# A change to a kernel

A Trainium2 kernel in raw Bass. Each change is traced through the code before it is run; then its result is given, and at the end why.

## The inputs

From the reference program:

~~~python
kernel_name = 'mk_seq_preln_d1_jaxref_r8_98e748'
_drawn_inputs = setup_inputs
def setup_inputs(seed: int=0):
    np.random.seed(seed)
    _w = jnp.asarray
    def _L0_attn_setup():
        import jax, jax.numpy as jnp
        import numpy as np
        FEATS = 128
        HEAD = 16
        HEAD_DIM = FEATS // HEAD
        EPS = 1e-12
        def _l2norm(t):
            n = jnp.sqrt(jnp.sum(t * t, axis=-1, keepdims=True))
            return t / jnp.maximum(n, EPS)
        key = jax.random.key(seed)
        ks = jax.random.split(key, 10)
        s = 0.02
        inp = {'x': jax.random.normal(ks[0], (4, 256, FEATS), dtype=jnp.float32), 'Wq': jax.random.normal(ks[1], (FEATS, FEATS), dtype=jnp.float32) * s, 'bq': jnp.zeros((FEATS,), dtype=jnp.float32), 'Wk': jax.random.normal(ks[2], (FEATS, FEATS), dtype=jnp.float32) * s, 'bk': jnp.zeros((FEATS,), dtype=jnp.float32), 'Wv': jax.random.normal(ks[3], (FEATS, FEATS), dtype=jnp.float32) * s, 'bv': jnp.zeros((FEATS,), dtype=jnp.float32), 'Wo': jax.random.normal(ks[4], (FEATS, FEATS), dtype=jnp.float32) * s, 'bo': jnp.zeros((FEATS,), dtype=jnp.float32), 'm': jnp.full((HEAD,), 0.5, dtype=jnp.float32)}
        return inp
    _L0_attn_in = _L0_attn_setup()
    def _L0_ffn_setup():
        import jax, jax.numpy as jnp
        import numpy as np
        B, S, H, E, K = (4, 256, 128, 8, 2)
        F = 4 * H
        key = jax.random.key(seed)
        ks = jax.random.split(key, 6)
        s_h = 1.0 / np.sqrt(H)
        s_f = 1.0 / np.sqrt(F)
        return {'x': jax.random.normal(ks[0], (B, S, H), dtype=jnp.float32), 'Wg': jax.random.uniform(ks[1], (E, H), minval=-s_h, maxval=s_h, dtype=jnp.float32), 'w1': jax.random.uniform(ks[2], (E, H, F), minval=-s_h, maxval=s_h, dtype=jnp.float32), 'b1': jax.random.uniform(ks[3], (E, F), minval=-s_h, maxval=s_h, dtype=jnp.float32), 'w2': jax.random.uniform(ks[4], (E, F, H), minval=-s_f, maxval=s_f, dtype=jnp.float32), 'b2': jax.random.uniform(ks[5], (E, H), minval=-s_f, maxval=s_f, dtype=jnp.float32)}
    _L0_ffn_in = _L0_ffn_setup()
    _d = {'L0_attn_x': _L0_attn_in['x'], 'L0_attn_Wq': _L0_attn_in['Wq'], 'L0_attn_bq': _L0_attn_in['bq'], 'L0_attn_Wk': _L0_attn_in['Wk'], 'L0_attn_bk': _L0_attn_in['bk'], 'L0_attn_Wv': _L0_attn_in['Wv'], 'L0_attn_bv': _L0_attn_in['bv'], 'L0_attn_Wo': _L0_attn_in['Wo'], 'L0_attn_bo': _L0_attn_in['bo'], 'L0_attn_m': _L0_attn_in['m'], 'L0_ffn_Wg': _L0_ffn_in['Wg'], 'L0_ffn_w1': _L0_ffn_in['w1'], 'L0_ffn_b1': _L0_ffn_in['b1'], 'L0_ffn_w2': _L0_ffn_in['w2'], 'L0_ffn_b2': _L0_ffn_in['b2']}
    _x0 = _d['L0_attn_x']
    _d['L0_attn_x'] = jax.random.normal(jax.random.fold_in(jax.random.key(seed), 1), (16, 256, 128), dtype=_x0.dtype)
    del _x0
    return _d
def setup_inputs(seed=0):
    import zlib
    import numpy as np
    out = dict(_drawn_inputs(seed))
    spreads = {'L0_attn_bq': (0.0, 0.597),
     'L0_attn_bk': (0.0, 0.298),
     'L0_attn_bv': (0.0, 0.297),
     'L0_attn_bo': (0.0, 0.1),
     'L0_attn_m': (0.5, 0.6)}
    factors = {'L0_attn_Wk': 3.393, 'L0_attn_Wv': 3.557, 'L0_ffn_b1': 8.0, 'L0_ffn_b2': 6.768}
    for name, (base, spread) in spreads.items():
        noise = np.random.default_rng([zlib.crc32(name.encode()), seed]).standard_normal(out[name].shape)
        drawn = base * np.exp(spread * noise) if base else spread * noise
        out[name] = jnp.asarray(drawn.astype(out[name].dtype))
    for name, factor in factors.items():
        out[name] = (out[name] * factor).astype(out[name].dtype)
    return out
~~~

## The kernel

This version passes the check below. Parts that the changes do not touch are left out, as marked.

~~~python
from contextlib import ExitStack
import numpy as np
import concourse.bass as bass
from concourse import mybir
P = 128
F32 = mybir.dt.float32
F32R = mybir.dt.float32r
BF16 = mybir.dt.bfloat16
I32 = mybir.dt.int32
ALU = mybir.AluOpType
ACT = mybir.ActivationFunctionType
AX = mybir.AxisListType.X
LN_EPS = 1e-5
L2_EPS = 1e-12
def moe_block(nc, x, Wq, bq, Wk, bk, Wv, bv, Wo, bo, m, Wg, w1, b1, w2, b2, out, xs, ys):
    NB, S, D = x.shape
    HEADS = m.shape[0]
    HD = D // HEADS
    E, _, F = w1.shape
    FC = F // P
    K = 2
    T = NB * S
    NT = T // P
    G = 4
    NG = NT // G
    BG = G * P // S
    TB = S // P
    R = 2
    SLOT = R * P
    REGION = T + SLOT
    ROW = D + 1
    NS = K * T // SLOT + E - 1
    ESH = (E - 1).bit_length()
    U = 8
    NR = (NS + 1) // U
    V = 11
    NREST = NS - E
    SENT_OUT = K * T
    AHEAD = 3
    EARLY = NG - 2
    SCATTERED = 16 * G * K
    assert D == P and (NS + 1) % U == 0 and U * ESH <= 24 and NG % 2 == 0 and NG >= 4 and E == NG and E == U
    x_v = x.rearrange("b (p u) f -> p b (u f)", p=P)
    out_v = out.rearrange("b (p u) f -> p b (u f)", p=P)
    ys_v = ys.rearrange("(b p u k) f -> p b (u k f)", p=P, u=TB, k=K)
    with ExitStack() as ctx:
        def sb(name, shape, dt=F32):
            return ctx.enter_context(nc.sbuf_tensor(name, shape, dt))
        def pb(name, shape, dt=F32):
            return ctx.enter_context(nc.psum_tensor(name, shape, dt))
        def sem(name):
            return ctx.enter_context(nc.semaphore(name))
        xin = sb("xin", [P, NT, D])
        x2 = sb("x2", [P, NT, D])
        w1s = sb("w1s", [P, E, F])
# ... lines 56 to 77 left out
        ones = sb("ones", [P, P], BF16)
# ... lines 79 to 123 left out
        spos = sb("spos", [P, G, K, E])
        slot = sb("slot", [P, 2, G, K], I32)
        cnt = sb("cnt", [1, E])
        cnti = sb("cnti", [1, E], I32)
        tilesi = sb("tilesi", [1, E], I32)
        tiles = sb("tiles", [1, E])
        tend = sb("tend", [1, E])
        tinc = sb("tinc", [1, E])
        esum = sb("esum", [1, NREST])
        rsum = sb("rsum", [1, NREST])
        etabf = sb("etabf", [1, NR * U])
        powers = sb("powers", [1, U])
        eshift = sb("eshift", [1, NR, U])
        epack = sb("epack", [1, NR], I32)
        least = sb("least", [1, 2])
        go = sb("go", [1, 1], I32)
        spare = xin[:].rearrange("p t d -> p (t d)")
        past = spare[0:1, 0:NREST * E].rearrange("p (s e) -> p s e", e=E)
        pinc = spare[0:1, NS * E:(NS + NREST) * E].rearrange("p (s e) -> p s e", e=E)
        dlog = spare[:, 2 * NS * E:2 * NS * E + NT * E].rearrange("p (t e) -> p t e", e=E)
        rtab = sb("rtab", [1, NREST], I32)
        etab = sb("etab", [1, NREST], I32)
        ptab = sb("ptab", [1, E], I32)
        onee = sb("onee", [1, E])
        esm = sb("esm", [P, NT])
        gate = sb("gate", [P, K, NT])
        ring = spare[:, 1024:]
        xt = [ring[:, j * R * ROW:(j + 1) * R * ROW].rearrange("p (a f) -> p a f", a=R) for j in range(V)]
        xTh = sb("xTh", [P, 2, SLOT], F32R)
        xTl = sb("xTl", [P, 2, SLOT], F32R)
        hThl = sb("hThl", [P, 2, 2, FC, SLOT], F32R)
# ... lines 155 to 160 left out
        y = [t[:, j * R * D:(j + 1) * R * D].rearrange("p (a d) -> p a d", a=R)
             for t, k in zip(spent, (2 * U * P // (R * D), U * P // (R * D))) for j in range(k)]
        assert len(y) >= V
        B = 4
        yback = w1s[:].rearrange("p e f -> p (e f)").rearrange("p (r g k d) -> p r g k d", r=B, k=K, g=G)
# ... lines 166 to 169 left out
        psQ = pb("psQ", [P, 512])
# ... lines 171 to 200 left out
        s_st = sem("s_st")
# ... lines 202 to 208 left out
        s_xn = sem("s_xn")
# ... lines 210 to 225 left out
        s_gm = sem("s_gm")
        s_psO = sem("s_psO")
        s_xb = sem("s_xb")
        s_x2 = sem("s_x2")
        s_psU = sem("s_psU")
        s_ux = sem("s_ux")
        s_u2 = sem("s_u2")
        s_u = sem("s_u")
        s_best = sem("s_best")
        s_bidx = sem("s_bidx")
        s_bf = sem("s_bf")
        s_sel = sem("s_sel")
        s_mask = sem("s_mask")
        s_msum = sem("s_msum")
        s_row = sem("s_row")
        s_free = sem("s_free")
        s_psW = sem("s_psW")
        s_b1 = sem("s_b1")
        s_stage = [sem(f"s_stage{i}") for i in range(2)]
        s_w1h = sem("s_w1h")
        s_w1l = sem("s_w1l")
        s_psPos = sem("s_psPos")
        s_seen = sem("s_seen")
        s_pos = sem("s_pos")
        s_sp = sem("s_sp")
        s_slot = sem("s_slot")
        s_scat = [sem(f"s_scat{i}") for i in range(2)]
        s_go = sem("s_go")
        s_cnt = sem("s_cnt")
        s_tb = sem("s_tb")
        s_ptab = sem("s_ptab")
# ... lines 257 to 281 left out
        block = ctx.enter_context(nc.Block())
        def after(eng, s, v):
            if not isinstance(v, int) or v > 0:
                eng.wait_ge(s, v)
        STEPS = range(-2, NG + 4)
        def group(g):
            return 0 <= g < NG
        def norm(n):
            a, b = group(n + 2), group(n - 1)
            return (0 if a else G, 2 * G if b else G, n + 3) if a or b else None
        def experts(eng, i):
            v = eng.value_load(epack[0:1, i:i + 1], min_val=0, max_val=E ** U - 1)
            return {i * U + j: (v >> (j * ESH)) & (E - 1) for j in range(U) if i * U + j < NS}
        def tiles_of(t, g):
            return t[:, bass.ds(g * G, G)]
        @block.sync
        def _(sp):
            def vector(v):
                return v.rearrange("(a f) -> a f", a=1)
# ... lines 301 to 306 left out
            sp.dma_start(wog[:, 0:D], Wo).then_inc(s_ea, 16)
            sp.dma_start(brow[0:1, 2 * D:3 * D], vector(bv)).then_inc(s_ea, 16)
            sp.dma_start(wv[:], Wv).then_inc(s_wa, 16)
            sp.dma_start(bocol[:], bo.rearrange("(f a) -> f a", a=1)).then_inc(s_bo, 16)
            sp.dma_start(bobc[:], bo.partition_broadcast(P)).then_inc(s_bo, 16)
            sp.dma_start(xin_v[:, BG:2 * BG], x_v[:, BG:2 * BG]).then_inc(s_xin[1], 16)
            sp.wait_ge(s_ea, 16 * 5)
            sp.wait_ge(s_wa, 16 * 3)
            sp.wait_ge(s_bo, 16 * 2)
            sp.dma_start(xin_v[:, 2 * BG:NB], x_v[:, 2 * BG:NB]).then_inc(s_xin[2], 16)
            sp.dma_start(b1s[:], b1.rearrange("e (c p) -> (e c) p", p=P)).then_inc(s_wb, 16)
            sp.dma_start(w1s[:], w1.rearrange("e d f -> d e f")).then_inc(s_wb, 16)
            sp.dma_start(w2s[:].rearrange("p e (c d) -> p e c d", c=FC),
                         w2.rearrange("e (c p) d -> p e c d", p=P)).then_inc(s_w2, 16)
            sp.dma_start(b2bc[:], b2.partition_broadcast(P)).then_inc(s_b2, 16)
            sp.sem_inc(s_free, 2)
            for n in range(NG - 2):
                sp.wait_ge(s_scat[n % 2], (n // 2 + 1) * (16 * G * K))
                sp.sem_inc(s_free, 1)
            sp.wait_ge(s_go, 3)
            arrived = sp.value_load(go[0:1, 0:1], min_val=(NG // 2 - 1) * SCATTERED, max_val=NG // 2 * SCATTERED)
            sp.wait_ge(s_b1, 1)
            for p in range(2):
                sp.wait_ge(s_scat[p], arrived)
            def load(s, r):
                v = s % V
                after(sp, s_back[v], 16 * R * (s // V))
                sp.dma_start(xt[v], xs[bass.ds(r, SLOT), :].rearrange("(p a) f -> p a f", a=R)).then_inc(s_xt[v], 16)
            for s in range(E):
                load(s, s * REGION)
            sp.wait_ge(s_pad, 16 * 2 * R)
            sp.wait_ge(s_ptab, 1)
            for e in range(E):
                r = sp.value_load(ptab[0:1, e:e + 1], min_val=0, max_val=E * REGION - SLOT)
                sp.dma_start(xs[bass.ds(r, SLOT), :], xs[E * REGION:E * REGION + SLOT, :]).then_inc(s_pad2, 16)
            def region_row(s):
                return sp.value_load(rtab[0:1, s - E:s - E + 1], min_val=0, max_val=E * REGION)
            def weights(s):
                e = sp.value_load(etab[0:1, s - E:s - E + 1], min_val=0, max_val=E - 1)
                sp.wait_ge(s_psH, 2 * (s - 1))
                sp.dma_start(stage_v[:, s % 2:s % 2 + 1], w1hl_v[:, bass.ds(e, 1), :, :]).then_inc(s_stage[s % 2], 16)
            sp.wait_ge(s_tab, 1)
            weights(E)
            first = [region_row(E + j) for j in range(2)]
            sp.wait_ge(s_pad2, 16 * E)
            for p in range(2):
                sp.wait_ge(s_scat[p], NG // 2 * SCATTERED)
            for s in range(E, NS):
                load(s, first[s - E] if s - E < len(first) else region_row(s))
                if s - AHEAD > E:
                    weights(s - AHEAD)
            for s in range(NS - AHEAD, NS):
                weights(s)
            for v in range(V):
                sp.wait_ge(s_back[v], 16 * R * ((NS - 1 - v) // V + 1))
            for c in range(NG):
                if c >= B:
                    sp.wait_ge(s_o, c - B + 1)
                sp.dma_start(yback[:, c % B].rearrange("p (b u) k d -> p b (u k d)", u=TB),
                             ys_v[:, c * BG:(c + 1) * BG]).then_inc(s_yb[c % B], 16)
            sp.wait_ge(s_out, 16 * NG)
        @block.gpsimd
        def _(pool):
            pool.memset(ident[:], 0.0)
            pool.memset(negmean[:], -1.0 / D)
            pool.memset(onerow[:], 1.0 / D)
            pool.memset(eps[:], LN_EPS)
            pool.memset(headmask[:], 1.0)
            pool.memset(tri[:], 1.0)
            pool.memset(padrow[:], 0.0)
            pool.memset(ones[:], 1.0)
            pool.memset(onee[:], 1.0)
            pool.memset(etabf[:], 0.0)
            for j in range(U):
                pool.memset(powers[0:1, j:j + 1], float(E ** j))
            pool.memset(seen[:], 0.0).then_inc(s_zero, 1)
            pool.wait_ge(s_zero, 1)
# ... lines 384 to 401 left out
            for c in range(3):
# ... lines 403 to 405 left out
                for q in range(t0, t0 + n, G):
                    pool.tensor_tensor(x2[:, q:q + G, :], xin[:, q:q + G, :],
                                       bobc[:].unsqueeze(1).to_broadcast([P, G, D]), ALU.add).then_inc(s_xb, 1)
            xs_bound = pool.to_reg(E * REGION - 1)
            ys_bound = pool.to_reg(K * T - 1)
            pool.wait_ge(s_pad, 16 * 2 * R)
            for g in range(NG):
# ... lines 413 to 415 left out
                for j in range(G):
                    for k in range(K):
                        pool.indirect_dma_start(
                            out=xs, out_offset=bass.IndirectOffsetOnAxis(ap=slot[:, p, j, k:k + 1], axis=0),
                            in_=row[:, p, j, k, :], in_offset=None,
                            bounds_check=xs_bound, oob_is_err=False
                        ).then_inc(s_scat[p], 16)
            for s in range(NS):
                v = s % V
# ... lines 425 to 431 left out
        def _(pe):
            def centred(dst, src, bias):
                mm = pe.matmul(dst, negmean[:], src, start=True, stop=bias is None)
                if bias is not None:
                    mm = pe.matmul(dst, onerow[:], bias, start=False, stop=True)
                return mm
            pe.wait_ge(s_zero, 2)
            pe.wait_ge(s_const, 2)
            pe.wait_ge(s_ea, 16 * 5)
            pe.transpose(psQ[:, 0:E], wgrow[:], ident[0:E, 0:E]).then_inc(s_pw, 1)
            pe.transpose(psX[:, 0:D], wog[:, 0:D], ident[:]).then_inc(s_pw, 1)
            pe.wait_ge(s_wa, 16 * 3)
            centred(psQK[:, 0:2 * D], wqk[:], brow[0:1, 0:2 * D]).then_inc(s_pw, 1)
            centred(psO[:, 0:D], wv[:], brow[0:1, 2 * D:3 * D]).then_inc(s_pw, 1)
            pe.wait_ge(s_ws, 1)
            centred(psG[:, 0:E], wgT[:], None).then_inc(s_pw, 1)
            pe.wait_ge(s_w, 3)
            pe.wait_ge(s_ws, 3)
            pe.matmul(psKV[:, 0:E], woT[:], wgT[:], start=True, stop=True)
            pe.matmul(psKV[:, E:2 * E], borep[:], wgT[:], start=True, stop=True).then_inc(s_pw, 1)
            def turn_x(g):
                if group(g):
                    after(pe, s_qT, g - 1)
                    if g == 0:
                        pe.wait_ge(s_ws, 2)
                    pe.wait_ge(s_xn, g + 1)
                    for j in range(G):
                        mm = pe.transpose(psX[:, j * P:(j + 1) * P], xn[:, g % 2, j, :], ident[:])
                    mm.then_inc(s_psX, 1)
            def project(g):
                if group(g):
                    pe.wait_ge(s_xnT, g + 1)
                    if g == 0:
                        pe.wait_ge(s_w, 3)
                    after(pe, s_qk, g)
                    for j in range(G):
                        mm = pe.matmul(psQK[:, j * 2 * D:(j + 1) * 2 * D], xnT[:, j, :], wqk[:], start=True, stop=True)
                    mm.then_inc(s_psQK, 1)
            def share_of_x(g):
                if group(g):
                    pe.wait_ge(s_xnT, g + 1)
                    after(pe, s_gm, g)
                    after(pe, s_pos, g - 1)
                    for j in range(G):
                        mm = pe.matmul(psUX[:, j, :], xnT[:, j, :], wgT[:], start=True, stop=True)
                    mm.then_inc(s_psU, 1)
            def keys_of_x(g):
                if group(g):
                    pe.wait_ge(s_qk, g + 1)
                    after(pe, s_mt, g)
                    for b in range(BG):
                        for t in range(TB):
                            mm = pe.matmul(psXK[:, b * D:(b + 1) * D], xn[:, g % 2, b * TB + t, :],
                                           qk[:, g % 2, b * TB + t, D:2 * D], start=t == 0, stop=t == TB - 1)
                    mm.then_inc(s_psXK, 1)
            def turn_q(g):
                if group(g):
                    pe.wait_ge(s_qk, g + 1)
                    after(pe, s_qT, g)
                    pe.wait_ge(s_xnT, min(g + 2, NG))
                    for j in range(G):
                        mm = pe.transpose(psX[:, j * P:(j + 1) * P], qk[:, g % 2, j, 0:D], ident[:])
                    mm.then_inc(s_psQ, 1)
            def values(g):
                if group(g):
                    pe.wait_ge(s_xk, g + 1)
                    pe.matmul(psMT, wv[:], xk[:], start=True, stop=True).then_inc(s_psMT, 1)
            def out_weights(g):
                if group(g):
                    pe.wait_ge(s_mt, g + 1)
                    pe.wait_ge(s_ux, g + 1)
                    for b in range(BG):
                        mm = pe.matmul(psGM[:, b, :], mt[:, b * D:(b + 1) * D], wog[:], start=True, stop=True)
                    mm.then_inc(s_psGM, 1)
            def attend(g):
                if group(g):
                    pe.wait_ge(s_qT, g + 1)
                    pe.wait_ge(s_gm, g + 1)
                    after(pe, s_x2, g)
                    for j in range(G):
                        mm = pe.matmul(psO4[:, j // 2, j % 2, :], qT[:, j, :], gm[:, j // TB, :], start=True, stop=True)
                    mm.then_inc(s_psO, 1)
            def places(g):
                if group(g):
                    pe.wait_ge(s_mask, g + 1)
                    after(pe, s_seen, g)
                    after(pe, s_pos, g)
                    pe.wait_ge(s_gm, min(g + 2, NG))
                    if g == EARLY:
                        pe.matmul(psCnt, ones[:, 0:1], seen[:], start=True, stop=True)
                    pe.matmul(psPos, tri[:], mask[:], start=True, stop=False)
                    for j in range(G - 1):
                        pe.matmul(psPos[:, j + 1:G, :], ones[:], mask[:, j:j + 1, :].to_broadcast([P, G - 1 - j, E]),
                                  start=False, stop=False)
                    pe.matmul(psPos, ones[:], seen[:].unsqueeze(1).to_broadcast([P, G, E]),
                              start=False, stop=True).then_inc(s_psPos, 1)
            def turn_b1():
                pe.wait_ge(s_wb, 16 * 2)
                pe.transpose(psQ[:, 0:E * FC], b1s[:], ident[0:E * FC, 0:E * FC]).then_inc(s_psW, 1)
            def count():
                pe.wait_ge(s_seen, NG)
                pe.wait_ge(s_pos, NG)
                pe.matmul(psCnt, ones[:, 0:1], seen[:], start=True, stop=True).then_inc(s_cnt, 1)
            for n in STEPS:
                if n == 2:
                    turn_b1()
                out_weights(n - 1)
                turn_x(n + 1)
                places(n - 2)
                attend(n - 1)
                share_of_x(n)
                keys_of_x(n)
                project(n + 1)
                turn_q(n)
                values(n)
            pe.wait_ge(s_x2, NG)
            pe.wait_ge(s_b1, 1)
            def turn_in(s):
                q, v = s % 2, s % V
                pe.wait_ge(s_xt[v], (s // V + 1) * 16)
                after(pe, s_xTl, s - 1)
                for a in range(R):
                    mm = pe.transpose(psXT[q][:, a * P:(a + 1) * P], xt[v][:, a, 0:D], ident[:])
                mm.then_inc(s_psXT, 1)
            def up(s):
                q = s % 2
                if s < E:
                    pe.wait_ge(s_w1l, s + 1)
                    w = w1hl[:, s]
                else:
                    pe.wait_ge(s_stage[q], 16 * ((s - E) // 2 + 1))
                    w = stage[:, q]
                pe.wait_ge(s_xTl, s + 1)
                after(pe, s_h, 2 * (s - 1))
                for c in range(FC):
                    at, to = slice(c * P, (c + 1) * P), psH[q][c // 2][:, c % 2 * SLOT:(c % 2 + 1) * SLOT]
                    pe.matmul(to, w[:, 0, at], xTh[:, q, :], start=True, stop=False)
                    pe.matmul(to, w[:, 0, at], xTl[:, q, :], start=False, stop=False)
                    mm = pe.matmul(to, w[:, 1, at], xTh[:, q, :], start=False, stop=True)
                    if c % 2:
                        mm.then_inc(s_psH, 1)
            def down(s, e):
# ... lines 574 to 576 left out
                if s == 1:
                    pe.wait_ge(s_tb, 1)
                after(pe, s_y, s - 1)
                pe.wait_ge(s_hTl, 2 * (s + 1))
                for a in range(R):
                    t, to = slice(a * P, (a + 1) * P), psY[q][:, a * 2 * D:(a + 1) * 2 * D]
                    for c in range(FC):
                        w = c * 2 * D
                        pe.matmul(to, hTh[:, q, c, t], w2hl[:, bass.ds(e, 1), w:w + 2 * D], start=c == 0, stop=False)
                    for c in range(FC):
                        w = c * 2 * D
                        mm = pe.matmul(to[:, 0:D], hTl[:, q, c, t], w2hl[:, bass.ds(e, 1), w:w + D],
                                       start=False, stop=c == FC - 1)
                mm.then_inc(s_psY, 1)
            e = {s: s for s in range(E)}
            turn_in(0)
            turn_in(1)
            up(0)
            count()
            for s in range(NS):
                if s + 2 < NS:
                    turn_in(s + 2)
                if s + 1 < NS:
                    up(s + 1)
                if s == E:
                    pe.wait_ge(s_tab, 1)
                if s % U == 0 and s >= E:
                    e.update(experts(pe, s // U))
                if s > 0:
                    down(s - 1, e[s - 1])
            down(NS - 1, e[NS - 1])
        @block.scalar
        def _(act):
            act.dma_start(mcol[:], m.rearrange("(h a) -> h a", a=1).to_broadcast([HEADS, HD])).then_inc(s_hm, 16)
            act.wait_ge(s_hm, 16)
            act.activation(mcol[:], mcol[:], ACT.Exp, scale=-1.0).then_inc(s_eb, 1)
            act.wait_ge(s_eb, 3)
            act.activation(mcol[:], mcol[:], ACT.Exp, scale=-float(np.log(S))).then_inc(s_eb, 1)
            def rows(g):
                if group(g):
                    act.wait_ge(s_free, g + 1)
                    act.wait_ge(s_shift, norm(g + 1)[2])
                    for j in range(G):
                        a = act.activation(row[:, g % 2, j, :, 0:D], tiles_of(x2, g)[:, j:j + 1, :].to_broadcast([P, K, D]),
                                           ACT.Identity, bias=shift[:, G + j:G + j + 1], scale=rstd[:, G + j:G + j + 1])
                    a.then_inc(s_row, 1)
            def turned_x(g):
                if group(g):
                    act.wait_ge(s_psX, g + 1)
                    after(act, s_psU, g)
                    act.copy(xnT[:], psX[:].rearrange("p (g t) -> p g t", g=G)).then_inc(s_xnT, 1)
            def deviation(n):
                if norm(n):
                    lo, hi, m = norm(n)
                    act.wait_ge(s_var, m)
                    act.activation(std[:, lo:hi], var[:, lo:hi], ACT.Sqrt, bias=eps[:, 0:1], scale=1.0 / D).then_inc(s_std, 1)
            def squares(g):
                if group(g):
                    act.wait_ge(s_psQK, g + 1)
                    after(act, s_n2r, g)
                    act.activation(sq[:].rearrange("p a d -> p (a d)"), psQK[:], ACT.Square).then_inc(s_sq, 1)
            def keys(g):
                if group(g):
                    act.wait_ge(s_psXK, g + 1)
                    act.copy(xk[:], psXK).then_inc(s_xk, 1)
            def normalised(g):
                if group(g):
                    act.wait_ge(s_shift, norm(g - 2)[2])
                    for j in range(G):
                        a = act.activation(xn[:, g % 2, j, :], tiles_of(xin, g)[:, j, :], ACT.Identity,
                                           bias=shift[:, j:j + 1], scale=rstd[:, j:j + 1])
                    a.then_inc(s_xn, 1)
            def turned_q(g):
                if group(g):
                    act.wait_ge(s_psQ, g + 1)
                    act.copy(qT[:], psX[:].rearrange("p (g t) -> p g t", g=G)).then_inc(s_qT, 1)
            def norms(g):
                if group(g):
                    act.wait_ge(s_n2, g + 1)
                    act.activation(nrm[:], n2[:], ACT.Sqrt).then_inc(s_nrm, 1)
            def out_weights(g):
                if group(g):
                    act.wait_ge(s_psGM, g + 1)
                    act.copy(gm[:], psGM).then_inc(s_gm, 1)
            def high_w1(e):
                if 0 <= e < E:
                    act.wait_ge(s_wb, 16 * 2)
                    act.copy(w1hl[:, e, 0, :], w1s[:, e, :]).then_inc(s_w1h, 1)
            def high_w2(e):
                if 0 <= e < E:
                    act.wait_ge(s_w2, 16)
                    act.copy(w2p[:, e, :, 0, :], w2s[:, e, :].rearrange("p (c d) -> p c d", c=FC)).then_inc(s_w2h, 1)
            for n in STEPS:
# ... lines 670 to 680 left out
                if n == -1:
                    act.wait_ge(s_zero, 2)
                    for a in range(R):
                        act.dma_start(xs[E * REGION + a * P:E * REGION + (a + 1) * P, :], padrow[:]).then_inc(s_pad, 16)
                        act.dma_start(xs[0:E * REGION, :].rearrange("(e r) f -> r e f", r=REGION)[a * P:(a + 1) * P],
                                      padrow[:].unsqueeze(1).to_broadcast([P, E, ROW])).then_inc(s_pad, 16)
                if n == NG + 1:
                    act.activation(warm[:, 1:2], eps[:], ACT.Gelu)
            def turned_in(s):
                act.wait_ge(s_psXT, s + 1)
                after(act, s_psH, 2 * (s - 1))
                act.copy(xTh[:, s % 2, :], psXT[s % 2]).then_inc(s_xTh, 1)
            def gelu(s, e):
                q = s % 2
                after(act, s_hTl, 2 * (s - 1))
                for c in range(FC):
                    if c % 2 == 0:
                        act.wait_ge(s_psH, 2 * s + c // 2 + 1)
                    a = act.activation(hT[:, q, c, :], psH[q][c // 2][:, c % 2 * SLOT:(c % 2 + 1) * SLOT], ACT.Gelu,
                                       bias=b1c[:, bass.ds(e * FC + c, 1)])
                    if c % 2:
                        a.then_inc(s_h, 1)
            def high(s):
                q = s % 2
                after(act, s_psY, s - 1)
                for i in range(2):
                    act.wait_ge(s_h, 2 * s + i + 1)
                    act.copy(hTh[:, q, 2 * i:2 * i + 2, :], hT[:, q, 2 * i:2 * i + 2, :]).then_inc(s_hTh, 1)
# ... lines 709 to 711 left out
            act.wait_ge(s_w2l, E)
            act.wait_ge(s_b1, 1)
            e = {s: s for s in range(E)}
            for s in range(NS):
# ... lines 716 to 725 left out
            for c in range(NG):
# ... lines 727 to 731 left out
                if c >= 1:
                    act.wait_ge(s_o, c)
                    act.dma_start(out_v[:, (c - 1) * BG:c * BG], x2_v[:, (c - 1) * BG:c * BG]).then_inc(s_out, 16)
            act.wait_ge(s_o, NG)
            act.dma_start(out_v[:, NB - BG:NB], x2_v[:, NB - BG:NB]).then_inc(s_out, 16)
        @block.vector
        def _(dve):
# ... lines 739 to 743 left out
            dve.wait_ge(s_eb, 1)
            dve.tensor_scalar(mcol[:], mcol[:], 1.0, None, ALU.add).then_inc(s_eb, 1)
            dve.wait_ge(s_eb, 2)
            dve.reciprocal(mcol[:], mcol[:]).then_inc(s_eb, 1)
            def weights():
                dve.wait_ge(s_pw, 1)
                dve.tensor_copy(wgT[:], psQ[:, 0:E]).then_inc(s_ws, 1)
                dve.wait_ge(s_pw, 2)
                dve.tensor_copy(woT[:], psX[:, 0:D]).then_inc(s_ws, 1)
                dve.wait_ge(s_bo, 32)
                dve.tensor_copy(borep[:], bocol[:].to_broadcast([P, P])).then_inc(s_ws, 1)
                dve.wait_ge(s_pw, 3)
                dve.tensor_tensor(wqk[:], psQK[:, 0:2 * D], wqk[:], ALU.add).then_inc(s_w, 1)
                dve.wait_ge(s_pw, 4)
                dve.tensor_tensor(wv[:], psO[:, 0:D], wv[:], ALU.add).then_inc(s_w, 1)
                dve.wait_ge(s_pw, 5)
                dve.tensor_tensor(wgT[:], psG[:, 0:E], wgT[:], ALU.add).then_inc(s_w, 1)
                dve.wait_ge(s_pw, 6)
                dve.tensor_copy(wog[:, D:D + E], psKV[:, 0:E]).then_inc(s_ws, 1)
                dve.tensor_copy(bog[:], psKV[:, E:2 * E].unsqueeze(1).to_broadcast([P, G, E])).then_inc(s_ws, 1)
                dve.wait_ge(s_eb, 4)
                dve.wait_ge(s_const, 2)
                dve.tensor_scalar(headmask[:], headmask[:], mcol[:, 0:1], None, ALU.mult).then_inc(s_cf, 1)
                dve.wait_ge(s_cf, 2)
                dve.wait_ge(s_ws, 5)
            def stats_of_x(g):
                if group(g):
                    dve.wait_ge(s_xin[min(g, 2)], 16)
                    for j in range(G):
                        b = dve.bn_stats(stats[:, j, :], tiles_of(xin, g)[:, j, :])
                    b.then_inc(s_st, 1)
            def stats_of_x2(g):
                if group(g):
                    dve.wait_ge(s_x2, g + 1)
                    for j in range(G):
                        b = dve.bn_stats(stats[:, G + j, :], tiles_of(x2, g)[:, j, :])
                    b.then_inc(s_st2, 1)
            def moments(n):
                if norm(n):
                    lo, hi, m = norm(n)
                    after(dve, s_st, min(n + 3, NG))
                    after(dve, s_st2, n)
                    dve.tensor_tensor(sv[:, lo:hi], stats[:, lo:hi, 1:3], stats[:, lo:hi, 4:6], ALU.add)
                    dve.tensor_tensor(md[:, lo:hi], stats[:, lo:hi, 1], stats[:, lo:hi, 4], ALU.subtract).then_inc(s_half, 1)
            def squared(n):
                if norm(n):
                    lo, hi, m = norm(n)
                    dve.wait_ge(s_half, 2 * m - 1)
                    dve.tensor_tensor(md[:, lo:hi], md[:, lo:hi], md[:, lo:hi], ALU.mult).then_inc(s_half, 1)
            def variance(n):
                if norm(n):
                    lo, hi, m = norm(n)
                    dve.wait_ge(s_half, 2 * m)
                    dve.scalar_tensor_tensor(out=var[:, lo:hi], in0=md[:, lo:hi], scalar=D / 4.0, in1=sv[:, lo:hi, 1],
                                             op0=ALU.mult, op1=ALU.add).then_inc(s_var, 1)
            def scale_and_shift(n):
                if norm(n):
# ... lines 801 to 803 left out
                    if group(n + 2):
                        dve.scalar_tensor_tensor(out=mms[:, 0:G], in0=sv[:, 0:G, 0], scalar=0.5, in1=std[:, 0:G],
                                                 op0=ALU.mult, op1=ALU.subtract).then_inc(s_mms, 1)
                        dve.tensor_copy(tiles_of(stdall, n + 2), std[:, 0:G])
                    dve.wait_ge(s_rstd, m)
# ... lines 809 to 817 left out
            def sums_of_squares(g):
                if group(g):
                    dve.wait_ge(s_sq, g + 1)
                    dve.tensor_reduce(n2[:], sq[:], AX, ALU.add).then_inc(s_n2r, 1)
            def bounded(g):
                if group(g):
                    dve.wait_ge(s_n2r, g + 1)
                    dve.tensor_scalar(n2[:], n2[:], L2_EPS * L2_EPS, None, ALU.max).then_inc(s_n2, 1)
            def inverse_norms(g):
                if group(g):
                    dve.wait_ge(s_nrm, g + 1)
                    dve.reciprocal(rn[:], nrm[:]).then_inc(s_rn, 1)
            def unit_qk(g):
                if group(g):
                    dve.wait_ge(s_rn, g + 1)
                    dve.tensor_tensor(qk[:, g % 2].rearrange("p g (h d) -> p (g h) d", d=HD),
                                      psQK[:].rearrange("p (a d) -> p a d", d=HD),
                                      rn[:].unsqueeze(2).to_broadcast([P, G * 2 * HEADS, HD]), ALU.mult).then_inc(s_qk, 1)
            def heads(g):
                if group(g):
                    dve.wait_ge(s_psMT, g + 1)
                    dve.tensor_tensor(mt[:].rearrange("p (b f) -> p b f", b=BG),
                                      psMT.rearrange("p (b f) -> p b f", b=BG),
                                      headmask[:].unsqueeze(1).to_broadcast([P, BG, D]), ALU.mult).then_inc(s_mt, 1)
            def share_of_x(g):
                if group(g):
                    dve.wait_ge(s_psU, g + 1)
                    dve.tensor_tensor(ux[:], psUX, tiles_of(stdall, g).unsqueeze(2).to_broadcast([P, G, E]),
                                      ALU.mult).then_inc(s_ux, 1)
            def share_and_bias(g):
                if group(g):
                    dve.wait_ge(s_ux, g + 1)
                    dve.tensor_tensor(tiles_of(uxall, g), ux[:], bog[:], ALU.add).then_inc(s_u2, 1)
            def attended(g):
                if group(g):
                    dve.wait_ge(s_psO, g + 1)
                    dve.wait_ge(s_u2, g + 1)
                    dve.tensor_tensor(u[:].rearrange("p (a b) e -> p a b e", a=2), psO4[:, :, :, D:D + E],
                                      tiles_of(uxall, g).rearrange("p (a b) e -> p a b e", a=2), ALU.add).then_inc(s_u, 1)
                    dve.wait_ge(s_xb, g + 1)
                    x2g = tiles_of(x2, g).rearrange("p (a b) d -> p a b d", a=2)
                    dve.tensor_tensor(x2g, psO4[:, :, :, 0:D], x2g, ALU.add).then_inc(s_x2, 1)
            def largest(g):
                if group(g):
                    dve.wait_ge(s_u, g + 1)
                    for j in range(G):
                        b = dve.max(best[:, j, :], u[:, j, :])
                    b.then_inc(s_best, 1)
            def where_largest(g):
                if group(g):
                    dve.wait_ge(s_best, g + 1)
                    for j in range(G):
                        b = dve.max_index(bidx[:, j, :], best[:, j, :], u[:, j, :])
                    b.then_inc(s_bidx, 1)
                    dve.tensor_copy(tiles_of(bestall, g), best[:])
            def as_float(g):
                if group(g):
                    dve.wait_ge(s_bidx, g + 1)
                    dve.tensor_copy(bidxf[:], bidx[:, :, 0:K]).then_inc(s_bf, 1)
            def chosen(g):
                if group(g):
                    dve.wait_ge(s_bf, g + 1)
                    dve.tensor_tensor(sel[:, g % 2], enum[:], bidxf[:].unsqueeze(3).to_broadcast([P, G, K, E]),
                                      ALU.is_equal).then_inc(s_sel, 1)
            def either(g):
                if group(g):
                    dve.wait_ge(s_sel, g + 1)
                    dve.tensor_tensor(mask[:], sel[:, g % 2, :, 0, :], sel[:, g % 2, :, 1, :], ALU.add).then_inc(s_mask, 1)
            def places(g):
                if group(g):
                    dve.wait_ge(s_psPos, g + 1)
                    if g == EARLY:
                        dve.tensor_reduce(least[0:1, 0:1], psCnt, AX, ALU.min).then_inc(s_go, 1)
                    dve.tensor_tensor(pos[:], psPos, regbase[:], ALU.add).then_inc(s_pos, 1)
                    dve.tensor_reduce(msum[:], mask[:].rearrange("p g e -> p e g"), AX, ALU.add).then_inc(s_msum, 1)
                    dve.wait_ge(s_pos, g + 1)
                    dve.tensor_tensor(spos[:], sel[:, g % 2], pos[:].unsqueeze(2).to_broadcast([P, G, K, E]),
                                      ALU.mult).then_inc(s_sp, 1)
                    dve.wait_ge(s_msum, g + 1)
                    dve.tensor_tensor(seen[:], seen[:], msum[:], ALU.add).then_inc(s_seen, 1)
                    dve.wait_ge(s_sp, g + 1)
                    dve.wait_ge(s_free, g + 1)
                    with nc.allow_low_precision(reason="row numbers below 2**24, summed in float32"):
                        dve.tensor_reduce(slot[:, g % 2], spos[:], AX, ALU.add)
                    dve.tensor_copy(row[:, g % 2, :, :, D:ROW].bitcast(I32).rearrange("p g k a -> p g (k a)"),
                                    dest[:, g * G:(g + 1) * G, :]).then_inc(s_slot, 1)
                    if g == EARLY:
                        dve.wait_ge(s_go, 1)
                        dve.tensor_scalar(least[0:1, 1:2], least[0:1, 0:1], float(SLOT), float(SCATTERED),
                                          ALU.is_lt, ALU.mult).then_inc(s_go, 1)
                        dve.wait_ge(s_go, 2)
                        dve.tensor_scalar(go[:], least[0:1, 1:2], float((NG // 2 - 1) * SCATTERED), None,
                                          ALU.add).then_inc(s_go, 1)
            def turned_b1():
                dve.wait_ge(s_psW, 1)
                dve.tensor_copy(b1c[:], psQ[:, 0:E * FC]).then_inc(s_b1, 1)
            def low_w1(e):
                if 0 <= e < E:
                    dve.wait_ge(s_w1h, e + 1)
                    dve.tensor_tensor(w1hl[:, e, 1, :], w1s[:, e, :], w1hl[:, e, 0, :].bitcast(F32),
                                      ALU.subtract).then_inc(s_w1l, 1)
            def low_w2(e):
                if 0 <= e < E:
                    dve.wait_ge(s_w2h, e + 1)
                    dve.tensor_tensor(w2p[:, e, :, 1, :], w2s[:, e, :].rearrange("p (c d) -> p c d", c=FC),
                                      w2p[:, e, :, 0, :].bitcast(F32), ALU.subtract).then_inc(s_w2l, 1)
            def counted():
                dve.wait_ge(s_cnt, 1)
                dve.scalar_tensor_tensor(out=ptab[:], in0=psCnt, scalar=float(SLOT), in1=regbase[0:1, 0, :],
                                         op0=ALU.max, op1=ALU.add).then_inc(s_ptab, 1)
                dve.tensor_scalar(cnti[:], psCnt, float(SLOT - 1), None, ALU.add).then_inc(s_tb, 1)
                dve.wait_ge(s_tb, 1)
                dve.tensor_scalar(tilesi[:], cnti[:], SLOT.bit_length() - 1, None, ALU.logical_shift_right).then_inc(s_tb, 1)
            def further_tiles():
                dve.wait_ge(s_tb, 2)
                dve.tensor_scalar(tiles[:], tilesi[:], -1.0, 0.0, ALU.add, ALU.max).then_inc(s_tb, 1)
                dve.wait_ge(s_tb, 3)
                dve.tensor_tensor_scan(tend[:], onee[:], tiles[:], 0.0, ALU.mult, ALU.add)
                dve.tensor_scalar(tinc[:], tiles[:], -float(SLOT), float(REGION), ALU.mult, ALU.add).then_inc(s_tb, 1)
            def experts_passed():
                dve.wait_ge(s_tb, 4)
                dve.tensor_tensor(past[:], sidx[:].unsqueeze(2).to_broadcast([1, NREST, E]),
                                  tend[:].unsqueeze(1).to_broadcast([1, NREST, E]), ALU.is_ge).then_inc(s_tb, 1)
            def passed_rows():
                dve.wait_ge(s_tb, 5)
                dve.tensor_reduce(esum[:], past[:], AX, ALU.add)
                dve.tensor_tensor(pinc[:], past[:], tinc[:].unsqueeze(1).to_broadcast([1, NREST, E]),
                                  ALU.mult).then_inc(s_tb, 1)
            def expert_digits():
                dve.wait_ge(s_tb, 6)
                dve.tensor_scalar(etabf[0:1, E:NS], esum[:], float(E - 1), None, ALU.min)
                dve.tensor_reduce(rsum[:], pinc[:], AX, ALU.add).then_inc(s_tb, 1)
            def packed():
                dve.wait_ge(s_tb, 7)
                dve.tensor_tensor(eshift[:], etabf[:].rearrange("p (i j) -> p i j", j=U),
                                  powers[:].unsqueeze(1).to_broadcast([1, NR, U]), ALU.mult)
                dve.scalar_tensor_tensor(out=rsum[:], in0=sidx[:], scalar=float(SLOT), in1=rsum[:],
                                         op0=ALU.mult, op1=ALU.add).then_inc(s_tb, 1)
                dve.wait_ge(s_tb, 8)
                with nc.allow_low_precision(reason="packed numbers below 2**24, summed in float32"):
                    dve.tensor_reduce(epack[:], eshift[:], AX, ALU.add)
                dve.tensor_scalar(etab[:], esum[:], float(E - 1), None, ALU.min)
                dve.tensor_scalar(rtab[:], rsum[:], float(SLOT), float(E * REGION), ALU.add, ALU.min).then_inc(s_tab, 1)
            def log_gates():
                dve.tensor_tensor(dlog[:], bestall[:], bestall[:, :, 0:1].to_broadcast([P, NT, E]),
                                  ALU.subtract).then_inc(s_dt, 1)
                dve.wait_ge(s_dt, 1)
                dve.tensor_tensor(dlog[:], dlog[:], rall[:].unsqueeze(2).to_broadcast([P, NT, E]),
                                  ALU.mult).then_inc(s_dlog, 1)
            for n in STEPS:
                scale_and_shift(n - 1)
# ... lines 969 to 993 left out
            def turned_in(s):
                dve.wait_ge(s_xTh, s + 1)
                dve.tensor_tensor(xTl[:, s % 2, :], psXT[s % 2], xTh[:, s % 2, :].bitcast(F32),
                                  ALU.subtract).then_inc(s_xTl, 1)
            def low(s):
                q = s % 2
                for i in range(2):
                    dve.wait_ge(s_hTh, 2 * s + i + 1)
                    dve.tensor_tensor(hTl[:, q, 2 * i:2 * i + 2, :], hT[:, q, 2 * i:2 * i + 2, :],
                                      hTh[:, q, 2 * i:2 * i + 2, :].bitcast(F32), ALU.subtract).then_inc(s_hTl, 1)
            def result(s, e):
                v = s % V
                both = psY[s % 2].rearrange("p (a d) -> p a d", a=R)
                dve.wait_ge(s_psY, s + 1)
                after(dve, s_back[v], 16 * R * (s // V))
                dve.tensor_tensor(y[v], both[:, :, D:2 * D], b2bc[:, bass.ds(e, 1), :].to_broadcast([P, R, D]),
                                  ALU.add).then_inc(s_yl, 1)
            def result_high(s):
                both = psY[s % 2].rearrange("p (a d) -> p a d", a=R)
                dve.wait_ge(s_yl, s + 1)
                dve.tensor_tensor(y[s % V], both[:, :, 0:D], y[s % V], ALU.add).then_inc(s_y, 1)
            dve.wait_ge(s_b2, 16)
            turned_in(0)
            turned_in(1)
            e = {s: s for s in range(E)}
            for s in range(NS):
                if s + 2 < NS:
                    turned_in(s + 2)
                if s >= 2:
                    result_high(s - 2)
                low(s)
                if s > 0:
                    if (s - 1) % U == 0 and s > E:
                        e.update(experts(dve, (s - 1) // U))
                    result(s - 1, e[s - 1])
                if s == 0:
                    counted()
                    further_tiles()
                if s == 1:
                    experts_passed()
                    passed_rows()
                if s == 2:
                    expert_digits()
                    packed()
                    dve.wait_ge(s_tab, 1)
                if s == E + 1:
                    log_gates()
            result_high(NS - 2)
            result(NS - 1, e[NS - 1])
            result_high(NS - 1)
            dve.wait_ge(s_elog, 1)
            dve.tensor_reduce(esm[:], dlog[:], AX, ALU.add).then_inc(s_gt, 1)
            dve.wait_ge(s_gt, 1)
            dve.reciprocal(gate[:, 0, :], esm[:]).then_inc(s_gt, 1)
            dve.wait_ge(s_gt, 2)
            dve.tensor_tensor(gate[:, 1, :], dlog[:, :, 1], gate[:, 0, :], ALU.mult).then_inc(s_gate, 1)
            for c in range(NG):
                dve.wait_ge(s_yb[c % B], (c // B + 1) * 16)
                for j in range(G):
# ... lines 1053 to 1061 left out
NAMES = ["x", "Wq", "bq", "Wk", "bk", "Wv", "bv", "Wo", "bo", "m"]
FFN = ["Wg", "w1", "b1", "w2", "b2"]
def kernel(**inputs):
# ... lines 1065 to 1068 left out
    for name in [f"L0_attn_{n}" for n in NAMES] + [f"L0_ffn_{n}" for n in FFN]:
        a = np.ascontiguousarray(inputs[name])
        arrays[f"in_{name}"] = a
        args.append(nc.dram_tensor(f"in_{name}", a.shape, mybir.dt.from_np(a.dtype), kind="ExternalInput").ap())
    nb, s, d = inputs["L0_attn_x"].shape
    e = inputs["L0_ffn_w1"].shape[0]
    args.append(nc.dram_tensor("out", (nb, s, d), F32, kind="ExternalOutput").ap())
    args.append(nc.dram_tensor("xs", (e * (nb * s + 2 * P) + 2 * P, d + 1), F32).ap())
    args.append(nc.dram_tensor("ys", (2 * nb * s, d), F32).ap())
# ... lines 1078 to 1081 left out
~~~

## The check

Each version is built for the chip and then run in the instruction-level simulator with its race detector on. The run must end, and the outputs must be finite and agree with the reference within bounds. A version can fail by a data race, a semaphore race, a deadlock, NaN or inf, wrong values, a read of memory that it has not written, or a refusal by the build. The simulator fills memory that was never written with NaN and refuses most reads of bytes that still belong to an earlier tile. The race detector takes semaphore waits and drains, with what follows from them, as order. Queue order serves between TensorE's matmuls and transposes, except in the row-tile case below; on another engine it does not order a compute instruction's write after an earlier compute instruction's read, whatever the distance. It also counts as data races, when nothing orders them, two engines on one PSUM bank and 32-partition quadrant, reads included; two matmuls from different row tiles of one tiling mode into one bank and quadrant; and two Pool instructions in which different Q7 cores both read or both write the same 16 partitions, the cores being counted from each operand's start partition. A wait on an engine's compute instruction covers its earlier compute instructions. Most reads of SBUF or PSUM bytes last written under another tensor's name are refused, padding included.

## Change 1, to the kernel above

~~~diff
--- before.py
+++ after.py
@@ -37,7 +37,7 @@
     NREST = NS - E
     SENT_OUT = K * T
     AHEAD = 3
-    EARLY = NG - 2
+    EARLY = NG - 3
     SCATTERED = 16 * G * K
     assert D == P and (NS + 1) % U == 0 and U * ESH <= 24 and NG % 2 == 0 and NG >= 4 and E == NG and E == U
     x_v = x.rearrange("b (p u) f -> p b (u f)", p=P)
@@ -136,7 +136,7 @@
         eshift = sb("eshift", [1, NR, U])
         epack = sb("epack", [1, NR], I32)
         least = sb("least", [1, 2])
-        go = sb("go", [1, 1], I32)
+        go = sb("go", [1, 2], I32)
         spare = xin[:].rearrange("p t d -> p (t d)")
         past = spare[0:1, 0:NREST * E].rearrange("p (s e) -> p s e", e=E)
         pinc = spare[0:1, NS * E:(NS + NREST) * E].rearrange("p (s e) -> p s e", e=E)
@@ -238,7 +238,6 @@
         s_mask = sem("s_mask")
         s_msum = sem("s_msum")
         s_row = sem("s_row")
-        s_free = sem("s_free")
         s_psW = sem("s_psW")
         s_b1 = sem("s_b1")
         s_stage = [sem(f"s_stage{i}") for i in range(2)]
@@ -319,15 +318,14 @@
             sp.dma_start(w2s[:].rearrange("p e (c d) -> p e c d", c=FC),
                          w2.rearrange("e (c p) d -> p e c d", p=P)).then_inc(s_w2, 16)
             sp.dma_start(b2bc[:], b2.partition_broadcast(P)).then_inc(s_b2, 16)
-            sp.sem_inc(s_free, 2)
-            for n in range(NG - 2):
-                sp.wait_ge(s_scat[n % 2], (n // 2 + 1) * (16 * G * K))
-                sp.sem_inc(s_free, 1)
-            sp.wait_ge(s_go, 3)
-            arrived = sp.value_load(go[0:1, 0:1], min_val=(NG // 2 - 1) * SCATTERED, max_val=NG // 2 * SCATTERED)
+            for p in range(2):
+                sp.wait_ge(s_scat[p], (EARLY + 1 - p) // 2 * SCATTERED)
+            sp.wait_ge(s_go, 4)
+            arrived = [sp.value_load(go[0:1, p:p + 1], min_val=(EARLY + 1 - p) // 2 * SCATTERED, max_val=NG // 2 * SCATTERED)
+                       for p in range(2)]
             sp.wait_ge(s_b1, 1)
             for p in range(2):
-                sp.wait_ge(s_scat[p], arrived)
+                sp.wait_ge(s_scat[p], arrived[p])
             def load(s, r):
                 v = s % V
                 after(sp, s_back[v], 16 * R * (s // V))
@@ -346,17 +344,16 @@
                 sp.wait_ge(s_psH, 2 * (s - 1))
                 sp.dma_start(stage_v[:, s % 2:s % 2 + 1], w1hl_v[:, bass.ds(e, 1), :, :]).then_inc(s_stage[s % 2], 16)
             sp.wait_ge(s_tab, 1)
-            weights(E)
-            first = [region_row(E + j) for j in range(2)]
+            first = [region_row(E + j) for j in range(AHEAD)]
             sp.wait_ge(s_pad2, 16 * E)
             for p in range(2):
                 sp.wait_ge(s_scat[p], NG // 2 * SCATTERED)
+            for j in range(AHEAD):
+                load(E + j, first[j])
             for s in range(E, NS):
-                load(s, first[s - E] if s - E < len(first) else region_row(s))
-                if s - AHEAD > E:
-                    weights(s - AHEAD)
-            for s in range(NS - AHEAD, NS):
                 weights(s)
+                if s + AHEAD < NS:
+                    load(s + AHEAD, region_row(s + AHEAD))
             for v in range(V):
                 sp.wait_ge(s_back[v], 16 * R * ((NS - 1 - v) // V + 1))
             for c in range(NG):
@@ -532,12 +529,20 @@
                 pe.wait_ge(s_seen, NG)
                 pe.wait_ge(s_pos, NG)
                 pe.matmul(psCnt, ones[:, 0:1], seen[:], start=True, stop=True).then_inc(s_cnt, 1)
+            def warm_up():
+                pe.wait_ge(s_b1, 1)
+                for _ in range(12):
+                    pe.matmul(psQ[:], ones[:], ones[:].unsqueeze(1).to_broadcast([P, G, P]), start=True, stop=True)
             for n in STEPS:
                 if n == 2:
                     turn_b1()
                 out_weights(n - 1)
                 turn_x(n + 1)
+                if n - 2 == NG - 1:
+                    warm_up()
                 places(n - 2)
+                if n - 2 == NG - 1:
+                    count()
                 attend(n - 1)
                 share_of_x(n)
                 keys_of_x(n)
@@ -592,7 +597,6 @@
             turn_in(0)
             turn_in(1)
             up(0)
-            count()
             for s in range(NS):
                 if s + 2 < NS:
                     turn_in(s + 2)
@@ -614,7 +618,7 @@
             act.activation(mcol[:], mcol[:], ACT.Exp, scale=-float(np.log(S))).then_inc(s_eb, 1)
             def rows(g):
                 if group(g):
-                    act.wait_ge(s_free, g + 1)
+                    after(act, s_scat[g % 2], g // 2 * SCATTERED)
                     act.wait_ge(s_shift, norm(g + 1)[2])
                     for j in range(G):
                         a = act.activation(row[:, g % 2, j, :, 0:D], tiles_of(x2, g)[:, j:j + 1, :].to_broadcast([P, K, D]),
@@ -896,7 +900,7 @@
                     dve.wait_ge(s_msum, g + 1)
                     dve.tensor_tensor(seen[:], seen[:], msum[:], ALU.add).then_inc(s_seen, 1)
                     dve.wait_ge(s_sp, g + 1)
-                    dve.wait_ge(s_free, g + 1)
+                    after(dve, s_scat[g % 2], g // 2 * SCATTERED)
                     with nc.allow_low_precision(reason="row numbers below 2**24, summed in float32"):
                         dve.tensor_reduce(slot[:, g % 2], spos[:], AX, ALU.add)
                     dve.tensor_copy(row[:, g % 2, :, :, D:ROW].bitcast(I32).rearrange("p g k a -> p g (k a)"),
@@ -906,8 +910,10 @@
                         dve.tensor_scalar(least[0:1, 1:2], least[0:1, 0:1], float(SLOT), float(SCATTERED),
                                           ALU.is_lt, ALU.mult).then_inc(s_go, 1)
                         dve.wait_ge(s_go, 2)
-                        dve.tensor_scalar(go[:], least[0:1, 1:2], float((NG // 2 - 1) * SCATTERED), None,
-                                          ALU.add).then_inc(s_go, 1)
+                        for p in range(2):
+                            landed = (EARLY + 1 - p) // 2
+                            dve.tensor_scalar(go[0:1, p:p + 1], least[0:1, 1:2], float(NG // 2 - landed),
+                                              float(landed * SCATTERED), ALU.mult, ALU.add).then_inc(s_go, 1)
             def turned_b1():
                 dve.wait_ge(s_psW, 1)
                 dve.tensor_copy(b1c[:], psQ[:, 0:E * FC]).then_inc(s_b1, 1)
@@ -1012,6 +1018,7 @@
                 both = psY[s % 2].rearrange("p (a d) -> p a d", a=R)
                 dve.wait_ge(s_yl, s + 1)
                 dve.tensor_tensor(y[s % V], both[:, :, 0:D], y[s % V], ALU.add).then_inc(s_y, 1)
+            counted()
             dve.wait_ge(s_b2, 16)
             turned_in(0)
             turned_in(1)
@@ -1027,7 +1034,6 @@
                         e.update(experts(dve, (s - 1) // U))
                     result(s - 1, e[s - 1])
                 if s == 0:
-                    counted()
                     further_tiles()
                 if s == 1:
                     experts_passed()
~~~

### Trace

1. Hunks.
- `EARLY` goes from 6 to 5 (NG=8, G=4, K=2, SCATTERED=128, NS=39, V=11); touches `psCnt`, `least`, `s_go`.
- `go` becomes [1,2].
- `s_free` is removed.
- Sync: relay loop removed; direct waits on `s_scat[p]`, `s_go`>=4, `arrived[p]`.
- Sync: `weights`/`load` reordered; three early `region_row`.
- PE: new `warm_up` into `psQ`; `count()` follows `places(7)` at n=9.
- PE: old `count()` after `up(0)` removed.
- ScalarE `rows` and VectorE `places` wait on `s_scat[g % 2]`.
- VectorE writes two `go` entries.
- `counted()` moves ahead of `turned_in(0)`.

2. Thresholds. `(EARLY + 1 - p) // 2` gives 3 for p=0 (groups 0,2,4) and 2 for p=1 (groups 1,3): exactly the groups before group 5, which `seen` holds when `places(5)` counts. So the fixed waits are 384 and 256. `least[1]` is 0 or 128. `go[0]` = least·1+384 is 384 or 512; `go[1]` = least·2+256 is 256 or 512. Both fit `min_val` and `max_val=512`. `s_go` gets 1+1+2 = 4 increments, and `sp.wait_ge(s_go, 4)` needs all, so both entries are written before the two `value_load`s. The operands have the form float in, two immediates, int32 out, in SBUF, which VectorE takes.

3. Is an expert short of 256 rows at group 5? Groups 0 to 4 hold 5·512·2 = 5120 assignments, 640 per expert on average. If the minimum is under 256, both waits become 512, all scatters. Otherwise rows 0..255 of each region came from groups 0 to 4, which the waits cover, and later groups write rows of 256 and above. Either value gives right rows in `load(s, s * REGION)`.

4. Are the `s_scat` waits ambiguous? The Trainium skill, "DMA: Bandwidth & Descriptors", warns that with two DMAs on one semaphore a later one's completions can fill the count for an earlier one. So a wait at 128·m is sound only if the waiter is ordered before the next batch on that semaphore is issued. ScalarE `rows(g)` waits (g//2)·128 and then increments `s_row`; VectorE waits the same and then increments `s_slot`. The Pool waits before each batch are left out (lines 413 to 415). Batch g reads `row` and `slot`, which are written after those waits, so batch g must follow both. For g=2: 128 on `s_scat[0]`; g=5: 256 on `s_scat[1]`; g=7: 384 on `s_scat[1]`. These two waits close.

5. The sync waits. What went with the removed block: `sp.wait_ge(s_scat[n % 2], ...)` up to 384 on both, each followed by `sp.sem_inc(s_free, 1)`. That put sync's pass of 384 on `s_scat[0]` before `rows(6)` and the slot write of group 6, hence before batch 6. A later wait at `arrived`=384 repeated a value already passed. Now sync waits 384 on `s_scat[0]` and 256 on `s_scat[1]` and signals nothing afterwards. Batch 6 raises `s_scat[0]` from 384 to 512; batch 5 raises `s_scat[1]` from 256 to 384. Does anything order these batches after sync's waits? Before it raises `s_slot`, VectorE `places(5)` waits on `s_psPos`, `s_pos`, `s_msum`, `s_sp`, `s_scat[1]`; `rows(5)` on `s_scat[1]`, `s_shift`. None of these is raised by sync after its waits; the DMAs sync issues before them precede the waits. The next sync action is a wait on `s_go`, then loads on `s_xt`. No printed line orders them.

6. How far does that go? Batch 5 is issued only after ScalarE and VectorE saw 256, when only batches 1 and 3 existed, so the count 256 always means those batches landed: the data is safe. Sync also reaches the fixed waits right after its `b2bc` DMA, long before group 5, and blocks there. Yet by semaphore order alone, the increments of batches 5 and 6 are unordered with sync's waits at 256 and 384. The check names an increment not ordered with a wait as a race. The increments that first reach 256 are all ordered before batch 5's through the waits of step 4, so different increments cannot meet the wait; the same holds for 384 and batch 6. Where `least[1]` is 0, the wait at `arrived` already stood unordered against batches 6 and 7 in value terms, being a repeat after the fixed wait, and remains a repeat here. The suspicion shrinks to a risk, with no stale byte traced.

7. `warm_up` at n=9. `ones` is BF16 [128,128]; the moving operand broadcasts to [128,4,128] = 512 columns, output `psQ[:]` 512 fp32, one bank. `ones` is written by a Pool memset before `s_zero`, and PE waits `s_zero` 2. Earlier readers of `psQ`: the `wgT` copy (`s_ws` 1, waited) and `turned_b1` (`pe.wait_ge(s_b1, 1)`). Which views alias `psQ` is left out (lines 166 to 200). If `psPos` lies in it, VectorE `places(6)` reads it and `warm_up` precedes `after(pe, s_pos, 7)`. At n=9 `out_weights(8)` and `turn_x(10)` are empty; PE's last printed wait on VectorE is in `attend(7)` at n=8: `after(pe, s_x2, 7)`, and `s_mt` 8 in `out_weights(7)`. Whether those follow `places(6)` depends on the left-out VectorE order. The wait `s_gm` in `places` suggests `psPos` shares the bank of `psGM`; the printed lines show no alias with `psQ`. Later writers of any view start with `start=True`. Open, unproven.

8. `count()` at n=9. It waits `s_seen` 8 and `s_pos` 8, raised by VectorE `places(7)`, which needs `s_psPos` 8 from the `places(7)` just issued. No cycle: those increments precede the `s_scat[1]` wait. The `psCnt` read at group 5 precedes the `s_seen` increments on VectorE, so it is covered. `counted()` waits `s_cnt` 1 at the end of the step loop and needs nothing from the expert phase.

9. Does `counted()` reading `psCnt` meet expert-phase PE writes? PE goes on to `turn_in(0)`, `turn_in(1)` into `psXT` after `s_x2`, `s_b1`, `s_xt`, without a wait on `counted()`; ScalarE reads `psXT` meanwhile. `up(0)` waits `s_xTl` 1, raised by `turned_in(0)`, now after `counted()`, so `psH` is covered. `down(1)` keeps `s_tb` 1, which points to `psCnt` lying in the bank of `psY[1]`; `down(0)` follows `up(0)` and is covered too. Only a `psXT` alias, not printed, would conflict.

10. Sync reorder. `load(8..10)` use v=8,9,10 with no `s_back` wait, after `s_pad2` 128 and `s_scat` 512. `weights(8)` waits `s_psH` 14, up(0..6), needing only loads 0..7. `load(11)` waits `s_back[0]` 32. `weights(s)` needs up(s-2); PE's `turn_in(s+2)` before `up(s+1)` needs `load(s+2)`, issued after `weights(s-1)`, which needs up(s-3), already issued. Last: `load(38)` at s=35, `weights(38)` waits 74. `stage[s % 2]` was last read by up(s-2), counted in 2(s-1). `rtab` index tops at 30 of 31. No cycle.

11. Weighing. No fault is certain. The sync waits of step 5 lost their relay, but step 6 shows the meeting increments are fixed. The riskiest new access is `warm_up` writing all of `psQ`, closed for its printed reader by `pe.wait_ge(s_b1, 1)`. A semaphore race report and an unseen bank alias are the remaining risks. The version is expected to pass.

Verdict before the run: it passes the check (chance of passing: 62 in 100).

### Result

The version failed with a data race.

~~~text
RaceCondition: Single-core race (core 0)
WRITE(xin) without proper synchronization with prior op READ(xin) which is Pool instruction #40, but this WRITE is only synchronized with Pool instructions through #39. The current op is SDMA packets on HWDGE queue of SP (qSPDynamicHW) engines 0,1,2,3,4,5,6,7,8,9,10,11,12,13,14,15 (#24 on engine 0).
Prior Instruction I-1279 :  PL TensorTensor out=[dt.float32@x2_set+3072:[[4096, 128], [1, 512]]] in=[dt.float32@xin_set+3072:[[4096, 128], [1, 512]], dt.float32@bobc_set:[[128, 128], [0, 4], [1, 128]]] op=AluOpType.add  update:S[s_xb]++1
Current Instruction I-103 :  SP DMACopy out=[dt.float32@xin_set+2830:[[4096, 128], [1, 258]]] in=[dt.float32@xs_set+3929856:[[258, 128], [1, 258]]] queue=qSPDynamicHW mode=Copy oob_is_err=True cce_op=AluOpType.bypass single_packet=False ant_dge_precooked=True  update:S[s_xt7]+=16
~~~

## Trying a fix

The current op is a sync load writing columns 2830 to 3087 of `xin`: 1024 + 7·258 = 2830, so `xt[7]`, load 7 of `load(s, s * REGION)`. The prior op is the Pool add into `x2` at columns 3072 to 3583, tiles 24 to 27, group 6. They share 16 columns. Sync learns of Pool's adds through `s_go`, raised in VectorE's `places(EARLY)` after `attended(EARLY)` waited for `s_xb` at EARLY + 1. With `EARLY = NG - 2` that was 7, group 6 included; `EARLY = NG - 3` makes it 6, matching Pool #39. Scatter completions do not supply the missing order. Sync needs its own `s_xb` wait before these loads; moving `EARLY` back would undo the earlier start. Loads 8 to 10 follow all scatters, hence `attended(7)`.

~~~diff
--- before.py
+++ after.py
@@ -331,4 +331,5 @@
                 after(sp, s_back[v], 16 * R * (s // V))
                 sp.dma_start(xt[v], xs[bass.ds(r, SLOT), :].rearrange("(p a) f -> p a f", a=R)).then_inc(s_xt[v], 16)
+            sp.wait_ge(s_xb, NG)
             for s in range(E):
                 load(s, s * REGION)
~~~

Eight `s_xb` increments cover every Pool add, and no increment is left uncounted. Pool issues its scatters after those adds in its program, so the wait brings no cycle. The other group 6 readers are ordered: `stats_of_x(6)` likely precedes `places(5)` on VectorE, and `normalised(6)` precedes it through `s_xn` 7 and `s_psPos` 6. Remaining risks are a bank alias of `psQ` in `warm_up` or a hidden race in the reordered expert loads; passing is likelier. Chance of passing: 83 in 100.

The patched version passed the check.

The run confirms that Pool's add was the missing order; the patched version was not run on a chip. The patch cures the fault and keeps `EARLY = NG - 3`. For load 7, `s_xb` 7 would do; at `NG` the eight loads also wait for group 7's add. That the adds run in group order rests on left-out lines. The run shows no other place to mend.

## Why change 1 failed

The check asks for order, through semaphore waits or drains, between an earlier read and a write of the same bytes on another engine. In the passing kernel `s_go` came from `places(6)`, which follows `attended(6)` and its `dve.wait_ge(s_xb, g + 1)`, so the chain existed by way of VectorE without a line of its own.

Harm on a chip is unsettled (not run). The add precedes the awaited scatters in Pool's program, but the Trainium skill, "GPSIMD Engine Reference", says consecutive Pool instructions are no barrier between Q7 cores.

The trace in hindsight. No step traced the destination of `load` back to `xin`; step 10 looked only at the reuse of its slots. Step 1 lists for `EARLY` only "`psCnt`, `least`, `s_go`". Step 3 closes with "Either value gives right rows in `load(s, s * REGION)`", which checks the source `xs` alone. The trace took `xt[v]` as free at its first load, although `after(sp, s_back[v], ...)` emits no wait for s < 11.

Following `xt` through `ring` and `spare` to `xin`, and setting the range of the first eight loads against an `s_go` now raised at group 5, would have exposed the Pool read.

Step 4's "sound only if" and step 6's "The check names an increment not ordered with a wait as a race" are too strict: an increment that a wait did not count is safe also when it is ordered after the increments that the wait counted, as those of batches 5 and 6 are here. Step 11 named the wrong riskiest access. The counts in steps 2, 3 and 10 recount correctly. The patched version keeps both the unrelayed `s_scat` waits and `warm_up`, so neither suspicion fails the check.

To carry over. When a change moves a release signal to an earlier trip, list the bytes that the released DMAs write, follow views back to the aliased tensor, and check that every earlier read or write of that range is still ordered before them, by the signal at its new count or by another wait.
